# A change to a kernel

A Trainium2 kernel in raw Bass. Each change is traced through the code before it is run; then its result is given, and at the end why.

## The inputs

From the reference program:

~~~python
kernel_name = 'mk_hybrid_d1_jaxref_r8_b0eea7'
~~~

The reference program's inputs, by name, type and shape:

~~~text
L0_attn_a_x: float32 [4, 1024, 128]
L0_attn_a_Wv: float32 [128, 256]
L0_attn_a_bv: float32 [256]
L0_attn_a_Wg: float32 [128, 256]
L0_attn_a_bg: float32 [256]
L0_attn_a_Win: float32 [128, 128]
L0_attn_a_bin_: float32 [128]
L0_attn_a_Wout: float32 [256, 128]
L0_attn_a_bout: float32 [128]
L0_attn_a_g_qq: float32 [128]
L0_attn_a_b_qq: float32 [128]
L0_attn_a_g_qk: float32 [128]
L0_attn_a_b_qk: float32 [128]
L0_attn_a_g_lq: float32 [128]
L0_attn_a_b_lq: float32 [128]
L0_attn_a_g_lk: float32 [128]
L0_attn_a_b_lk: float32 [128]
L0_attn_b_q_w: float32 [16, 64, 128]
L0_attn_b_q_b: float32 [16, 1, 64]
L0_attn_b_k_w: float32 [16, 64, 128]
L0_attn_b_k_b: float32 [16, 1, 64]
L0_attn_b_v_w: float32 [16, 64, 128]
L0_attn_b_v_b: float32 [16, 1, 64]
L0_attn_b_l_w: float32 [128, 1024]
L0_attn_b_l_b: float32 [1, 128]
L0_ffn_Wr: float32 [128, 8]
L0_ffn_W1: float32 [8, 128, 512]
L0_ffn_b1: float32 [8, 512]
L0_ffn_W2: float32 [8, 512, 128]
L0_ffn_b2: float32 [8, 128]
~~~

## The kernel

This version passes the check below. Parts that the changes do not touch are left out, as marked.

~~~python
from contextlib import ExitStack
import concourse.bass as bass
from concourse import mybir
F32 = mybir.dt.float32
F32R = mybir.dt.float32r
BF16 = mybir.dt.bfloat16
U32 = mybir.dt.uint32
I32 = mybir.dt.int32
ALU = mybir.AluOpType
ACT = mybir.ActivationFunctionType
X_AXIS = mybir.AxisListType.X
P = 128
B = 4
S = 1024
T = S // P
HALF = 512
# ... lines 17 to 20 left out
CAP = int(S / E * 1.25)
HID = 512
HC = HID // P
SLOTS = E * CAP
ST = SLOTS // P
HEADS = 16
HD = 64
PAIRS = HEADS // 2
# ... lines 29 to 31 left out
WQ, WQ2, WK, WV = 0, P, 2 * P, 3 * P
def bass_hybrid(nc, x, wv, bv, wg, win, wout, bout, cols_a, wr, w1, b1, w2, b2, wqkv, bqk, bvv, wl, bl, out):
    with ExitStack() as keep:
        def sb(name, shape, dt=F32, stack=keep):
            return stack.enter_context(nc.sbuf_tensor(name, shape, dt))
        def sem(name):
            return keep.enter_context(nc.semaphore(name))
        bank = keep.enter_context(nc.psum_tensor("bank", [P, 8, HALF], F32))
        xres = sb("xres", [P, B * T, P])
        xhat = sb("xhat", [P, T, P])
        xhat_r = sb("xhat_r", [P, T, P])
# ... lines 43 to 60 left out
        before = sb("before", [P, P], BF16)
# ... lines 62 to 67 left out
        wl_sb = sb("wl_sb", [P, PAIRS, P])
        bqk_sb = sb("bqk_sb", [P, PAIRS, 3])
        bvv_sb = sb("bvv_sb", [P, PAIRS, P])
        wqkv_sb = sb("wqkv_sb", [P, PAIRS, 4 * P])
        xslots = nc.dram_tensor("xslots", [B * SLOTS, P], F32, kind="Internal").ap()
        owners = nc.dram_tensor("owners", [B * SLOTS, 2], F32, kind="Internal").ap()
        yslots = nc.dram_tensor("yslots", [B * SLOTS, P], F32, kind="Internal").ap()
# ... lines 75 to 98 left out
        f_sub, f_exp, f_m, f_idx = sem("f_sub"), sem("f_exp"), sem("f_m"), sem("f_idx")
        f_kept = sem("f_kept")
        f_plc = sem("f_plc")
        f_xs, f_ha, f_ya, f_ys = (sem(n) for n in ("f_xs", "f_ha", "f_ya", "f_ys"))
        f_sc, f_ld, f_st, f_comb = (sem(n) for n in ("f_sc", "f_ld", "f_st", "f_comb"))
# ... lines 104 to 111 stand in the diff
        c_ctx = [sem("c_ctx0"), sem("c_ctx1")]
        c_out, c_res = sem("c_out"), sem("c_res")
        m_xhat, m_tr, m_xT = (sem(n) for n in ("m_xhat", "m_tr", "m_xT"))
        g_full, g_free, g_xhat, g_exp, g_chosen, g_idx = (sem(n) for n in ("g_full", "g_free", "g_xhat", "g_exp", "g_chosen", "g_idx"))
        g_sc, g_ld, g_st, g_comb = (sem(n) for n in ("g_sc", "g_ld", "g_st", "g_comb"))
        g_ga = [sem("g_ga0"), sem("g_ga1")]
        g_late = sem("g_late")
# ... lines 119 to 124 left out
        def hold(engine, s, value):
            engine.wait_ge(s, value)
            engine.sem_inc(waits, 1)
# ... lines 128 to 138 left out
        per_row = {
# ... lines 140 to 143 left out
            f_xs: 3, f_ha: E, f_ya: E, f_ys: 3, f_ld: 16, f_st: 16, f_comb: 2 * T,
# ... lines 145 to 147 left out
        def shift_vector(v, step, c0, done, n=T):
# ... lines 149 to 208 left out
        def last_norm_vector(v, step):
# ... lines 210 to 213 left out
            v.wait_ge(g_sc, 256 * B)
# ... lines 215 to 231 left out
        def xT_lo_vector(v, row):
            for h in range(2):
                c = slice(h * HALF, (h + 1) * HALF)
                v.wait_ge(la_hi, 2 * row + h + 1)
                nc.vector.tensor_tensor(xT_lo[:, c], xT[:, c], xT_hi[:, c].bitcast(F32), ALU.subtract).then_inc(la_lo, 1)
# ... lines 237 to 250 left out
        def route_turn_scalar(a, k, bk):
            for h in range(2):
                a.wait_ge(lf_tr, 2 * k + h + 1)
                nc.scalar.activation(xT_r[:, h * HALF:(h + 1) * HALF], bank[:, bk + h, :], ACT.Copy).then_inc(lf_xT, 1)
        def cols(i, n=P):
            return slice(i * n, (i + 1) * n)
# ... lines 257 to 272 left out
        row_ring = sb("row_ring", [P, B, 2 * T], U32, stack=stage_f)
        row_s = sb("row_s", [P, 2, T], U32, stack=stage_f)
# ... lines 275 to 278 left out
        yg = sb("yg", [P, 2, T, P], stack=stage_f)
        POS_A, POS_F = (5, HALF - T * E), (1, 0)
        TR = [(2, 0, 4), (3, 4, 8), (4, 8, ST)]
# ... lines 282 to 304 left out
        AHEAD = [(0, 0, 4), (1, 4, 8), (0, 8, ST)]
# ... lines 306 to 386 left out
        def first_norm_scalar(a):
            def beside(e):
                if e == E:
                    for h in range(2):
                        c = slice(h * HALF, (h + 1) * HALF)
                        a.wait_ge(m_tr, h + 1)
                        nc.scalar.activation(xT[:, c], bank[:, LN_MAIN + h, :], ACT.Copy).then_inc(m_xT, 1)
# ... lines 394 to 397 left out
        def slots_scalar(a, m, places):
            for i, (bk, lo, hi) in enumerate(places):
                a.wait_ge(f_str, 3 * m + i + 1)
                nc.scalar.activation(xsT[:, lo * P:hi * P], bank[:, bk, 0:(hi - lo) * P], ACT.Copy).then_inc(f_xs, 1)
        def slots_ahead_scalar(a, m, parts):
            for i in parts:
                bk, lo, hi = AHEAD[i]
                a.wait_ge(f_str, 3 * m + i + 1)
                nc.scalar.activation(xsT[:, lo * P:hi * P], bank[:, bk, 0:(hi - lo) * P], ACT.Copy).then_inc(f_xs, 1)
# ... lines 407 to 443 left out
        def logits_vector(v, step, m, bk):
# ... lines 445 to 447 left out
            nc.vector.tensor_tensor(lg[:], logits, over_e(nmax[:]), ALU.subtract).then_inc(f_sub, 1)
# ... lines 449 to 480 left out
        def place_gpsimd(p, step, m):
# ... lines 482 to 498 left out
            nc.gpsimd.tensor_copy(row_s[:], skip[:]).then_inc(f_idx, 1)
# ... lines 500 to 511 left out
        def first_answers_vector(v, step):
            def add(k, t):
                nc.vector.scalar_tensor_tensor(out=row_of(0, t), in0=yg[:, k, t, :], scalar=wtok_ring[:, 0, k * T + t:k * T + t + 1],
                                               in1=row_of(0, t), op0=ALU.mult, op1=ALU.add).then_inc(f_comb, 1)
            for q in range(4):
                v.wait_ge(f_gq[q], 64)
                for k in range(2):
                    if k == 1:
                        v.wait_ge(f_comb, 2 * T + 4 * q + 2)
                    for t in (2 * q, 2 * q + 1):
                        add(k, t)
                v.wait_ge(f_comb, 2 * T + 4 * q + 4)
                stats_vector(v, step, T, 0, (2 * q, 2 * q + 1))
        def scatter(p, m, tiles):
            for c in tiles:
                k, t = c // T, c % T
                nc.gpsimd.indirect_dma_start(out=xslots[:, :], out_offset=bass.IndirectOffsetOnAxis(ap=row_s[:, k, t:t + 1], axis=0),
                                             in_=route_rows(m - 1)[:, t, :], in_offset=None,
                                             bounds_check=B * SLOTS - 1, oob_is_err=False).then_inc(f_sc, 16)
# ... lines 531 to 562 left out
        def gather(p, step, m, b):
# ... lines 564 to 567 left out
            for q in range(4):
                for k in range(2):
                    beside_expert(p, 11 + 2 * q + k)
                    for t in (2 * q, 2 * q + 1):
                        nc.gpsimd.indirect_dma_start(out=yg[:, k, t, :], out_offset=None, in_=yslots[:, :],
                                                     in_offset=bass.IndirectOffsetOnAxis(ap=row_g[:, k, t:t + 1], axis=0),
                                                     bounds_check=B * SLOTS - 1, oob_is_err=False).then_inc(f_gq[q], 16)
        def load_slots(sp, m, b):
            hold(sp, f_st, 16 * m)
            hold(sp, f_sc, 256 * m)
            sp.dma_start(slots_sb[:], xslots[bass.ds(b * SLOTS, SLOTS), :].rearrange("(i p) c -> p i c", p=P)).then_inc(f_ld, 16)
        def store_slots(sp, m, b):
            hold(sp, f_ys, 3 * (m + 1))
            sp.dma_start(yslots[bass.ds(b * SLOTS, SLOTS), :].rearrange("(i p) c -> p i c", p=P), slots_sb[:]).then_inc(f_st, 16)
# ... lines 582 to 603 left out
        def a_tensor(pe, row, route=None, places=None, turn=False, slots=None):
# ... lines 605 to 695 left out
        def a_scalar(a, row, route=None, turn=False):
            r = row + 1
            for h in range(2):
                a.wait_ge(a_xproj, 2 * r + h + 1)
                nc.scalar.activation(base[:, cols(h, HALF)], bank[:, 1 - h, :], ACT.Silu, bias=ca[:, 2:3]).then_inc(a_xs, 1)
# ... lines 701 to 706 left out
            nc.scalar.activation(lqT[:], base[:], ACT.Identity, bias=ca[:, 8:9], scale=ca[:, 7:8]).then_inc(a_lq, 1)
# ... lines 708 to 714 left out
            for h in range(2):
                a.wait_ge(a_u, 2 * r + h + 1)
                nc.scalar.activation(relu_m[:, cols(h, HALF)], relu_m[:, cols(h, HALF)], ACT.Square).then_inc(a_usq, 1)
# ... lines 718 to 735 left out
        def a_vector(v, step, row, route=None, places=None):
# ... lines 737 to 754 left out
            for i, (dst, c) in enumerate(((lkT, 9), (qkT, 5), (qqT, 3))):
                nc.vector.tensor_scalar(dst[:], base[:], ca[:, c:c + 1], ca[:, c + 1:c + 2], ALU.mult, ALU.add).then_inc(a_feat, 1)
# ... lines 757 to 781 left out
            for h in range(2):
                v.wait_ge(a_usq, 2 * r + h + 1)
                nc.vector.tensor_tensor(attnT[:, cols(h, HALF)], relu_m[:, cols(h, HALF)], attnT[:, cols(h, HALF)],
# ... lines 785 to 799 left out
            for e in range(EH):
                if e == 1 and row == 1:
                    a_stats_vector(v, step, 3)
                for h in range(2):
                    v.wait_ge(a_o, 4 * r + 2 * e + h + 1)
                    nc.vector.tensor_tensor(gateT[:, e, cols(h, HALF)], bank[:, (2 if e == 0 else 0) + h, :],
                                            gateT[:, e, cols(h, HALF)], ALU.mult).then_inc(a_gated, 1)
# ... lines 807 to 811 left out
                xT_lo_vector(v, row + 1)
            if route is not None:
                choose_vector(v, step, route + 1)
            if row == B - 1:
# ... lines 816 to 828 stand in the diff
        ctxT = [sb(f"ctxT{i}", [P, S], stack=stage_c) for i in range(2)]
        xTs = [xT, sb("xT1", [P, S], stack=stage_c)]
        SC = [(0, 1), (2, 3)]
        CX = (4, 5)
        PJ = (6, 7)
        FIRST_PJ = (7, 6, 5, 2, 4, 5)
        STEPS = PAIRS * T
        LAST = B * STEPS - 1
        NPAIRS = B * PAIRS
        def rows(h):
            return slice(h * HD, (h + 1) * HD)
# ... lines 840 to 851 left out
        LONG = ("lg", "down")
        CHUNK = {}
        for b in range(B):
            for s, (kind, i) in sorted(chunks_of(b).items()):
# ... lines 856 to 861 stand in the diff
            if pi == 0 and k == 0:
                pe.wait_ge(load_c, 48)
            if pi == 0 and k < 2:
                pe.wait_ge(m_xT, k + 1)
# ... lines 866 to 874 stand in the diff
                    for h in range(2):
                        ins = nc.tensor.matmul(bank[rows(h), bk, cols(t)], xT_c[:, cols(8 * (k - 4) + 2 * t + h, HD)],
                                               wqkv_sb[:, row, WV:WV + P], start=True, stop=True)
            ins.then_inc(c_proj, 1)
        def split(g):
            return g not in CHUNK and not (g - 1 in CHUNK and CHUNK[g - 1][1] in ("lg", "pos"))
        def pj_bank(g):
            if split(g):
                return bank[:, PJ[0]:PJ[0] + 2, 0:HALF // 2]
            return bank[:, PJ[0], :].rearrange("p (b c) -> p b c", c=HALF // 2)
        def project_piece(g, r, first, t):
            pi, k = g // T + 1, g % T
# ... lines 887 to 897 stand in the diff
                ins = nc.tensor.matmul(bank[rows(h), bk, cols(i)], xT_c[rows(r), cols(8 * (k - 4) + 2 * t + h, HD)],
                                       wqkv_sb[rows(r), row, WV:WV + P], start=first and i == 0, stop=not first and i == n - 1)
            return ins
        def out_piece(g, r, first, t):
            pi, k = g // T - 1, g % T - 6
            bk, i, n = (PJ[0] + t // 2, t % 2, 2) if split(g) else (PJ[0], t, 4)
            for h in range(2):
                ins = nc.tensor.matmul(bank[rows(h), bk, cols(i)], ctxT[pi % 2][rows(r), cols(8 * k + 2 * t + h, HD)],
                                       wl_sb[rows(r), pi % PAIRS, :], start=first and i == 0, stop=not first and i == n - 1)
            return ins
        def pj_piece(g, r, first, t):
            return project_piece(g, r, first, t) if g % T < 6 else out_piece(g, r, first, t)
        def pj_done(g):
            return c_proj if g % T < 6 else c_out
        def out_tensor(pe, pi, n, bk):
            if n == 0:
                for half in range(2):
                    pe.wait_ge(c_ctx[half], pi + 1)
            for t in range(4):
                for h in range(2):
                    ins = nc.tensor.matmul(bank[rows(h), bk, cols(t)], ctxT[pi % 2][:, cols(8 * n + 2 * t + h, HD)], wl_sb[:, pi % PAIRS, :],
                                           start=True, stop=True)
            ins.then_inc(c_out, 1)
        def out_vector(v, pi, n, src):
            b = pi // PAIRS
            v.wait_ge(c_out, 2 * pi + n + 1)
            if n == 0:
                v.wait_ge(c_res, 2 * pi)
            xr = xres[:, b * T + 4 * n:b * T + 4 * n + 4, :]
# ... lines 927 to 967 stand in the diff
                ins = nc.tensor.matmul(bank[rows(h), CX[n], :], vsc[s][rows(r), rows(h)], prob[g % 3][h][rows(r), cols(n, HALF)],
                                       start=(j == 0 and first), stop=(j == T - 1 and not first))
            return ins
        def context_low(pe, g):
# ... lines 972 to 974 left out
            elif pi > 0:
# ... lines 976 to 983 left out
        def score_max(v, g, h):
            s = g % 2
            v.wait_ge(c_qk, 2 * g + h + 1)
            nc.vector.tensor_reduce(nmx[:, 2 * s + h:2 * s + h + 1], bank[:, SC[h][0]:SC[h][0] + 2, :],
                                    mybir.AxisListType.XY, ALU.max, negate=True).then_inc(c_max, 1)
        def score_exp(a, g):
# ... lines 990 to 992 left out
            for h in range(2):
                a.wait_ge(c_max, 2 * g + h + 1)
                nc.scalar.activation(prob[g % 3][h][:].rearrange("p (n c) -> p n c", c=HALF), bank[:, SC[h][0]:SC[h][0] + 2, :],
                                     ACT.Exp, bias=nmx[:, 2 * s + h:2 * s + h + 1],
                                     accum_out=zsum[:, 2 * s + h:2 * s + h + 1]).then_inc(c_exp, 1)
        def scale_v(v, step, g):
# ... lines 999 to 1003 left out
            nc.vector.tensor_tensor(vsc[s][:].rearrange("p (h c) -> p h c", c=HD),
                                    vst[pi % 2][:, j, :].rearrange("p (h c) -> p h c", c=HD),
                                    zinv[:, 2 * s:2 * s + 2].unsqueeze(2).to_broadcast([P, 2, HD]), ALU.mult).then_inc(c_vs, 1)
        def ctx_low_vector(v, pi):
# ... lines 1008 to 1010 left out
            nc.vector.tensor_copy(ctxT[pi % 2][:, cols(0, HALF)], bank[:, CX[0], :]).then_inc(c_ctx[0], 1)
        def ctx_high_scalar(a, pi):
# ... lines 1013 to 1015 left out
            nc.scalar.activation(ctxT[pi % 2][:, cols(1, HALF)], bank[:, CX[1], :], ACT.Copy).then_inc(c_ctx[1], 1)
        def pj_wait(pe, pi, j):
            if j == 0 and (pi + 1) % PAIRS == 0:
                pe.wait_ge(g_free, chunk_at(pi // PAIRS, 29) + 1)
            if j == 6:
                for half in range(2):
                    pe.wait_ge(c_ctx[half], pi)
            if j == 0 and pi >= 2:
                pe.wait_ge(c_res, 2 * (pi - 1))
            elif j == 0 and pi == 0:
                pe.wait_ge(c_hi, 2)
            elif j == 0:
                pe.wait_ge(c_pev, 2 * (pi + 1))
            elif j < 5:
                pe.wait_ge(c_hi, 4 * (pi + 1) + j)
# ... lines 1031 to 1057 left out
        def chunk_piece(pe, g, r, first, q):
# ... lines 1059 to 1097 left out
            if last:
                ins.then_inc(g_half if first else g_full, 1)
        def chunk_scalar(a, g):
            b = g // STEPS
            n, kind, i = CHUNK[g]
            src = bank[:, PJ[1], :]
# ... lines 1104 to 1110 left out
            if kind == "xr":
                nc.scalar.activation(xT_r[:, cols(i, HALF)], src, ACT.Copy).then_inc(g_free, 1)
            elif kind == "ln":
                nc.scalar.activation(xTs[(b + 1) % 2][:, cols(i, HALF)], src, ACT.Copy).then_inc(g_free, 1)
            elif kind == "slots":
                lo, hi = TR[i][1:]
                nc.scalar.activation(xsT[:, lo * P:hi * P], src[:, 0:(hi - lo) * P], ACT.Copy).then_inc(g_free, 1)
            elif kind == "answers":
                lo, hi = TR[i][1:]
# ... lines 1120 to 1127 left out
            else:
                nc.scalar.activation(yT[:, cols(i, CAP)], src[:, 0:CAP], ACT.Identity, bias=b2_sb[:, i:i + 1]).then_inc(g_free, 1)
# ... lines 1130 to 1139 left out
        def newton_vector(v, step, c0, rounds, first, n=T):
# ... lines 1141 to 1152 left out
        def xhat_vector(v, c0, b, xh, half, done, count=1):
# ... lines 1154 to 1157 left out
        def c_norm_vector(v, step, b, piece):
# ... lines 1159 to 1167 left out
            elif piece < 7:
                if b == 1:
                    v.wait_ge(m_xT, 2)
# ... lines 1171 to 1177 left out
        def f_norm_vector(v, step, b, piece):
            fb, c0 = (b - 1) % B, 0
            if piece < 2:
                if b > 0:
                    v.wait_ge(c_res, 2 * (PAIRS * b - 1) + 1 + piece)
# ... lines 1183 to 1189 left out
            else:
                if b > 0:
                    v.wait_ge(g_sc, 256 * b)
# ... lines 1193 to 1195 left out
        def f_route_vector(v, step, b, piece):
            fb, bk = (b - 1) % B, PJ[1]
# ... lines 1198 to 1205 left out
            if piece == 0:
                v.wait_ge(g_full, n_lg + 1)
                step.then(nc.vector.tensor_reduce(nmax[:], logits, X_AXIS, ALU.max))
                nc.vector.tensor_tensor(lg[:], logits, over_e(nmax[:]), ALU.subtract).then_inc(g_free, 1)
# ... lines 1210 to 1220 left out
            elif piece == 3:
# ... lines 1222 to 1225 left out
                step.then(nc.vector.tensor_tensor(rowmat[:], tmp[:], rowbase[:, fb:fb + 1, :].to_broadcast([P, T, E]), ALU.add))
                step.done(nc.vector.tensor_tensor(oh_row[:], oh[:], rowmat[:].unsqueeze(1).to_broadcast([P, 2, T, E]), ALU.mult))
                step.then(nc.vector.tensor_tensor(oh_kept[:], oh[:], keepmat[:].unsqueeze(1).to_broadcast([P, 2, T, E]), ALU.mult))
            else:
                step.done(nc.vector.tensor_reduce(rowf[:], oh_row[:], X_AXIS, ALU.add))
                step.then(nc.vector.tensor_reduce(kept[:], oh_kept[:], X_AXIS, ALU.add))
                step.done(nc.vector.tensor_copy(row_ring[:, fb, :], rowf[:].rearrange("p k t -> p (k t)")))
                step.then(nc.vector.tensor_scalar(skip[:], kept[:], -SKIPPED, SKIPPED, ALU.mult, ALU.add))
                step.done(nc.vector.tensor_tensor(wtok_ring[:, fb, :], ptop[:].rearrange("p k t -> p (k t)"),
                                                  kept[:].rearrange("p k t -> p (k t)"), ALU.mult))
                nc.vector.tensor_tensor(row_s[:], rowf[:], skip[:], ALU.add).then_inc(g_idx, 1)
        def f_combine_vector(v, step, b, k, tiles):
            fb = (b - 2) % B
            if b < B or k == 0:
                v.wait_ge(g_ga[k], 16 * T * b)
            elif tiles[0] == 0:
                v.wait_ge(g_ga[k], 16 * (T * b - T // 2))
            else:
                v.wait_ge(g_late, 16 * (T // 2))
# ... lines 1245 to 1248 left out
            for t in tiles:
                c = k * T + t
                nc.vector.scalar_tensor_tensor(out=row_of(fb, t), in0=yg[:, k, t, :], scalar=wtok_ring[:, fb, c:c + 1], in1=row_of(fb, t),
                                               op0=ALU.mult, op1=ALU.add).then_inc(g_comb, 1)
        def first_combine_vector(v, step, fb, k, tiles):
            v.wait_ge(*((f_ga[k], 16 * T) if fb == 1 else (f_gb[k], 16 * T)))
            if k == 0:
# ... lines 1256 to 1262 stand in the diff
                                               op0=ALU.mult, op1=ALU.add).then_inc(f_comb, 1)
        COMBINE_AT = 36
        COMBINE_0 = {5: (1, 0, 0, 4), 6: (1, 0, 4, 8), 14: (1, 1, 0, 4), 15: (1, 1, 4, 8),
                     43: (2, 0, 0, 4), 46: (2, 0, 4, 8), 52: (2, 1, 0, 4), 55: (2, 1, 4, 8)}
        def side_vector(v, step, g):
            b, s = g // STEPS, g % STEPS
            if b == 0 and s in COMBINE_0:
                fb, k, lo, hi = COMBINE_0[s]
                first_combine_vector(v, step, fb, k, range(lo, hi))
            if b > 0 and COMBINE_AT <= s < COMBINE_AT + 2 * T:
                k, t = divmod(s - COMBINE_AT, T)
# ... lines 1274 to 1284 left out
        def c_tensor(pe):
# ... lines 1286 to 1289 left out
            for h in range(2):
                scores(pe, 0, h)
            for k in range(4, 6):
                project(pe, 0, k, FIRST_PJ[k])
            for h in range(2):
                scores(pe, 1, h)
# ... lines 1296 to 1381 left out
            pe.wait_ge(c_res, 2 * (NPAIRS - 1))
            pe.wait_ge(g_free, len(CHUNK))
            for n in range(2):
                out_tensor(pe, NPAIRS - 1, n, PJ[n])
            slots_tensor(pe, B, slots_sb, TR[:2] + [(0, *TR[2][1:])])
        def c_scalar(a):
            for k in range(4):
                qk_evac(a, 0, k, bank[:, FIRST_PJ[k], :].rearrange("p (b c) -> p b c", c=HALF // 2))
            score_exp(a, 0)
            score_exp(a, 1)
            for g in range(LAST + 1):
# ... lines 1393 to 1395 left out
                if 1 <= j < 5 and pi < NPAIRS - 1:
# ... lines 1397 to 1401 left out
                if g < LAST - 1:
                    score_exp(a, g + 2)
            ctx_high_scalar(a, NPAIRS - 1)
        def c_vector(v, step):
            v.wait_ge(load_c, 48)
# ... lines 1407 to 1414 stand in the diff
            scale_v(v, step, 0)
            for g in range(LAST + 1):
                pi, j = g // T, g % T
                if g < LAST - 1:
                    score_max(v, g + 2, 0)
                if g < LAST:
                    scale_v(v, step, g + 1)
                if g < LAST - 1:
                    score_max(v, g + 2, 1)
                side_vector(v, step, g)
                if j in (4, 5) and pi < NPAIRS - 1:
                    v_evac(v, pi + 1, j, pj_bank(g))
                if j == T - 1:
                    ctx_low_vector(v, pi)
                if j >= 6 and pi > 0:
                    out_vector(v, pi - 1, j - 6, pj_bank(g))
# ... lines 1431 to 1440 stand in the diff
        def store_third(sp, h):
            hold(sp, g_comb, 2 * T * B - 4 * (1 - h))
# ... lines 1443 to 1460 stand in the diff
                    if b == 0:
                        hold(sp, f_st, 16 * B)
                    else:
                        hold(sp, g_st, 16 * b)
                    hold(sp, g_sc, 256 * (b + 1))
                    sp.dma_start(slots_sb[:], xslots[slots, :].rearrange("(i p) c -> p i c", p=P)).then_inc(g_ld if b < B - 1 else f_ld, 16)
                if s == 63 and b < B - 1:
                    hold(sp, g_free, chunk_at(b, 62) + 1)
                    sp.dma_start(yslots[slots, :].rearrange("(i p) c -> p i c", p=P), slots_sb[:]).then_inc(g_st, 16)
                if s == COMBINE_AT + 2 * T + 1 and b >= 2:
                    hold(sp, g_comb, 2 * T * b)
# ... lines 1472 to 1491 stand in the diff
                hold(p, f_h, E * m + (4, 5, 7, 8)[i])
            elif i < 6:
# ... lines 1494 to 1536 stand in the diff
        oh_t = [sb(f"oh{t}", [P, SLOTS], F32R, stack=stage_p) for t in range(T)]
        stage_p.close()
        owns = sb("owns", [P, ST, S], F32R, stack=stage_t)
        answers = sb("answers", [P, ST, 2 * P], F32R, stack=stage_t)
        owner = sb("owner", [P, 2, T, 2], stack=stage_t)
        slot_owner = sb("slot_owner", [P, ST, 2], stack=stage_t)
        token_no = sb("token_no", [P, S], stack=stage_t)
# ... lines 1544 to 1546 left out
        def split_last(p, step):
            hold(p, lf_xhat, 2 * B)
            for h in range(2):
                t = slice(4 * h, 4 * h + 4)
                nc.gpsimd.tensor_copy(xh_hi[:, t, :], xhat_r[:, t, :]).then_inc(t_hi, 1)
                p.wait_ge(t_hi, h + 1)
                nc.gpsimd.tensor_tensor(xh_lo[:, t, :], xhat_r[:, t, :], xh_hi[:, t, :].bitcast(F32), ALU.subtract).then_inc(t_lo, 1)
            for k in range(2):
                step.done(nc.gpsimd.iota(owner[:, k, :, 0], [[P, T]], base=0, channel_multiplier=1, allow_small_or_imprecise_dtypes=True))
            nc.gpsimd.iota(token_no[:], [[1, S]], base=0, channel_multiplier=0, allow_small_or_imprecise_dtypes=True).then_inc(t_hi, 1)
        def owners_gpsimd(p, step):
# ... lines 1558 to 1560 left out
            for k in range(2):
                for t in range(T):
                    if k == 1 and t in (4, 6):
                        hold(p, f_h, E * (B + 1) + t // 2)
                    nc.gpsimd.indirect_dma_start(out=owners[:, :], out_offset=bass.IndirectOffsetOnAxis(ap=row_s[:, k, t:t + 1], axis=0),
                                                 in_=owner[:, k, t, :], in_offset=None,
                                                 bounds_check=B * SLOTS - 1, oob_is_err=False).then_inc(t_own, 16)
        def spread_vector(v, step, m, b):
# ... lines 1569 to 1586 left out
            v.wait_ge(g_sc, 256 * B)
            nc.vector.tensor_tensor(row_s[:], rowf[:], skip[:], ALU.add).then_inc(f_idx, 1)
# ... lines 1589 to 1597 left out
        TR_LAST = [(0, 0, 4), (1, 4, 7), (2, 7, ST)]
        ANSWERS = (3, 4, 5, 6)
        def answers_scalar(a, m, parts):
            a.wait_ge(t_ld, 16)
            for n in parts:
                bk, lo, hi = TR_LAST[n]
                a.wait_ge(f_ytr, 3 * m + n + 1)
                for i in range(lo, hi):
                    nc.scalar.activation(answers[:, i, 0:P], bank[:, bk, cols(i - lo)], ACT.Copy, scale=slot_owner[:, i, 1:2]).then_inc(t_ahi, 1)
# ... lines 1607 to 1611 left out
        def answers_vector(v, parts):
            for n in parts:
                bk, lo, hi = TR_LAST[n]
                v.wait_ge(t_ahi, hi)
                for i in range(lo, hi):
                    nc.vector.scalar_tensor_tensor(out=answers[:, i, P:2 * P], in0=bank[:, bk, cols(i - lo)], scalar=slot_owner[:, i, 1:2],
                                                   in1=answers[:, i, 0:P].bitcast(F32), op0=ALU.mult, op1=ALU.subtract).then_inc(t_alo, 1)
        def answers_turn_tensor(pe, n):
            bk, lo, hi = TR_LAST[n]
# ... lines 1621 to 1687 left out
        def _(sp):
# ... lines 1689 to 1691 left out
            for dst, src in ((wa_sb[:, 0:P], win), (wa_sb[:, WG:WVA], wg), (wa_sb[:, WVA:], wv)):
                sp.dma_start(dst, src).then_inc(load_w, 16)
# ... lines 1694 to 1706 left out
            sp.dma_start(wqkv_sb[:], wqkv).then_inc(load_c, 16)
# ... lines 1708 to 1711 left out
            for m, dst in ((2, slots2), (3, slots3)):
# ... lines 1713 to 1716 left out
                sp.dma_start(dst, xslots[(m - 1) * SLOTS:m * SLOTS, :].rearrange("(i p) c -> p i c", p=P)).then_inc(f_ld, 16)
# ... lines 1718 to 1721 left out
            sp.dma_start(slot_owner[:], owners[(B - 1) * SLOTS:B * SLOTS, :].rearrange("(i p) c -> p i c", p=P)).then_inc(t_ld, 16)
# ... lines 1723 to 1732 left out
        def _(p):
# ... lines 1734 to 1763 left out
            nc.gpsimd.tensor_tensor(wa_lo[:], wa_sb[:], wa_hi[:].bitcast(F32), ALU.subtract).then_inc(a_split, 1)
# ... lines 1765 to 1767 left out
            for slots, i in [(d, i) for d in (xslots, yslots) for i in range(B * ST // T)]:
                nc.gpsimd.dma_start(slots[i * S:(i + 1) * S, :].rearrange("(t p) c -> p t c", p=P), xhat_r[:]).then_inc(zeroed, 16)
            nc.gpsimd.dma_start(owners.rearrange("(p i) c -> p (i c)", p=P), xhat_r[:, 0, 0:B * SLOTS * 2 // P]).then_inc(zeroed, 16)
# ... lines 1771 to 1781 left out
            nc.gpsimd.tensor_copy(row_s[:], skip[:]).then_inc(f_idx, 1)
            hold(p, f_idx, 4)
            for i in range(8):
                beside_expert(p, 3 + i)
                scatter(p, 3, [2 * i, 2 * i + 1])
            gather(p, step, 1, 0)
# ... lines 1788 to 1794 stand in the diff
            nc.scalar.activation(warm[:], warm[:], ACT.Silu).then_inc(warmed, 1)
            a.wait_ge(load_w, 48)
            nc.scalar.activation(wa_hi[:], wa_sb[:], ACT.Copy).then_inc(a_split, 1)
            a.wait_ge(la_warm, 1)
            xhat_scalar(N_MAIN[0], 0, xhat, 1, la_half)
# ... lines 1800 to 1903 left out
~~~

## The check

Each version is built for the chip and then run in the instruction-level simulator with its race detector on. The run must end, and the outputs must be finite and agree with the reference within bounds. A version can fail by a data race, a semaphore race, a deadlock, NaN or inf, wrong values, a read of memory that it has not written, or a refusal by the build. The simulator fills memory that was never written with NaN and refuses most reads of bytes that still belong to an earlier tile. The race detector takes semaphore waits and drains, with what follows from them, as order. Queue order serves between TensorE's matmuls and transposes, except in the row-tile case below; on another engine it does not order a compute instruction's write after an earlier compute instruction's read, whatever the distance. It also counts as data races, when nothing orders them, two engines on one PSUM bank and 32-partition quadrant, reads included; two matmuls from different row tiles of one tiling mode into one bank and quadrant; and two Pool instructions in which different Q7 cores both read or both write the same 16 partitions, the cores being counted from each operand's start partition. A wait on an engine's compute instruction covers its earlier compute instructions. Most reads of SBUF or PSUM bytes last written under another tensor's name are refused, padding included.

## Change 1, to the kernel above

~~~diff
--- before.py
+++ after.py
@@ -104,8 +104,8 @@
         f_ga = [sem("f_ga0"), sem("f_ga1")]
         f_gq = [sem(f"f_gq{q}") for q in range(4)]
         f_gb = [sem("f_gb0"), sem("f_gb1")]
-        c_dup = [sem("c_dup0"), sem("c_dup1")]
-        c_first, c_second = ([sem(f"{n}{h}") for h in range(2)] for n in ("c_first", "c_second"))
+        c_dup, c_dup2 = ([sem(f"{n}{h}") for h in range(2)] for n in ("c_dup", "c_dup2"))
+        c_short, c_split = sem("c_short"), sem("c_split")
         c_proj, c_hi, c_pev = (sem(n) for n in ("c_proj", "c_hi", "c_pev"))
         c_low, c_high, c_phalf, g_half = sem("c_low"), sem("c_high"), sem("c_phalf"), sem("g_half")
         c_qk, c_max, c_exp, c_vs, c_av = (sem(n) for n in ("c_qk", "c_max", "c_exp", "c_vs", "c_av"))
@@ -816,13 +816,13 @@
                 a_residual_vector(v, row)
         stage_a.close()
         stage_c = ExitStack()
-        qst = [sb(f"q{i}", [P, S], stack=stage_c) for i in range(2)]
-        kst = [sb(f"k{i}", [P, S], stack=stage_c) for i in range(2)]
-        kst2 = [sb(f"ks{i}", [P, S], stack=stage_c) for i in range(2)]
+        qk = [sb(f"qk{i}", [P, HALF], stack=stage_c) for i in range(2)]
+        q_hi = [sb(f"q_hi{i}", [P, S], F32R, stack=stage_c) for i in range(2)]
+        q_lo = [sb(f"q_lo{i}", [P, S], F32R, stack=stage_c) for i in range(2)]
+        k_hi, k_lo, ks_hi, ks_lo = (sb(n, [P, S], F32R, stack=stage_c) for n in ("k_hi", "k_lo", "ks_hi", "ks_lo"))
         vst = [sb(f"v{i}", [P, T, P], stack=stage_c) for i in range(2)]
         prob = [[sb(f"prob{i}{h}", [P, S], stack=stage_c) for h in range(2)] for i in range(3)]
         vsc = [sb(f"vsc{i}", [P, P], stack=stage_c) for i in range(2)]
-        yg2 = sb("yg2", [P, 2, T, P], stack=stage_c)
         nmx = sb("nmx", [P, 4], stack=stage_c)
         zsum = sb("zsum", [P, 4], stack=stage_c)
         zinv = sb("zinv", [P, 4], stack=stage_c)
@@ -856,6 +856,8 @@
                 CHUNK[b * STEPS + s] = (len(CHUNK), kind, i)
         def chunk_at(b, s):
             return CHUNK[b * STEPS + s][0]
+        QK_PART = ((WK, 0), (WQ, 0), (WQ2, 1), (WK, 1))
+        QK_BIAS = ((2, 1.0), (0, HD ** -0.5), (1, HD ** -0.5), (2, 1.0))
         def project(pe, pi, k, bk):
             b, row = pi // PAIRS, pi % PAIRS
             xT_c = xTs[b % 2]
@@ -866,9 +868,9 @@
             elif row == 0 and k == 0:
                 pe.wait_ge(g_free, chunk_at(b - 1, 29) + 1)
             if k < 4:
-                c = (WK, WK, WQ, WQ2)[k]
+                c, half = QK_PART[k]
                 for h in range(2):
-                    ins = nc.tensor.matmul(bank[rows(h), bk, :], wqkv_sb[:, row, c + h * HD:c + (h + 1) * HD], xT_c[:, cols(k % 2, HALF)],
+                    ins = nc.tensor.matmul(bank[rows(h), bk, :], wqkv_sb[:, row, c + h * HD:c + (h + 1) * HD], xT_c[:, cols(half, HALF)],
                                            start=True, stop=True)
             else:
                 for t in range(4):
@@ -887,11 +889,11 @@
             b, row = pi // PAIRS, pi % PAIRS
             xT_c = xTs[b % 2]
             if k < 4:
-                c = (WK, WK, WQ, WQ2)[k]
+                c, half = QK_PART[k]
                 n = HALF // 2 if split(g) else HALF
                 for h in range(2):
                     ins = nc.tensor.matmul(bank[rows(h), PJ[0] + t, 0:n], wqkv_sb[rows(r), row, c + h * HD:c + (h + 1) * HD],
-                                           xT_c[rows(r), k % 2 * HALF + t * n:k % 2 * HALF + (t + 1) * n], start=first, stop=not first)
+                                           xT_c[rows(r), half * HALF + t * n:half * HALF + (t + 1) * n], start=first, stop=not first)
                 return ins
             bk, i, n = (PJ[0] + t // 2, t % 2, 2) if split(g) else (PJ[0], t, 4)
             for h in range(2):
@@ -927,41 +929,63 @@
             xr = xr.rearrange("p (b t) c -> p b t c", b=2)
             nc.vector.tensor_tensor(xr, src.rearrange("p b (t c) -> p b t c", c=P), xr, ALU.add).then_inc(c_res, 1)
         def qk_evac(a, pi, k, src):
-            row, par = pi % PAIRS, pi % 2
-            if pi == 0 and k == 2:
+            n, row = 4 * pi + k, pi % PAIRS
+            if n == 1:
                 a.wait_ge(c_bias, 1)
+            if n > 1:
+                a.wait_ge(c_split, n - 1)
             a.wait_ge(c_proj, 6 * pi + k + 1)
-            dst = (kst if k < 2 else qst)[par][:, cols(k % 2, HALF)].rearrange("p (b c) -> p b c", c=HALF // 2)
-            c, scale = ((2, 1.0), (2, 1.0), (0, HD ** -0.5), (1, HD ** -0.5))[k]
+            dst = qk[n % 2][:].rearrange("p (b c) -> p b c", c=HALF // 2)
+            c, scale = QK_BIAS[k]
             nc.scalar.activation(dst, src, ACT.Identity, bias=bqk_sb[:, row, c:c + 1], scale=scale).then_inc(c_hi, 1)
+        def short_parts(pi, k):
+            hi, lo = (q_hi[pi % 2], q_lo[pi % 2]) if k in (1, 2) else (k_hi, k_lo)
+            c = cols(QK_PART[k][1], HALF)
+            return hi[:, c], lo[:, c]
+        def split_vector(v, k):
+            hi, lo = short_parts(0, k)
+            full = qk[k % 2][:]
+            v.wait_ge(c_hi, k + 1)
+            nc.vector.tensor_copy(hi, full).then_inc(c_short, 1)
+            v.wait_ge(c_short, k + 1)
+            nc.vector.tensor_tensor(lo, full, hi.bitcast(F32), ALU.subtract).then_inc(c_split, 1)
+        def split_gpsimd(p, pi, k):
+            n = 4 * pi + k
+            hi, lo = short_parts(pi, k)
+            full = qk[n % 2][:]
+            p.wait_ge(c_hi, n + 1)
+            if k == 0:
+                p.wait_ge(c_qk, 2 * (T * (pi - 1) + T // 2))
+            elif k == 3:
+                p.wait_ge(c_qk, 2 * T * pi)
+            nc.gpsimd.tensor_copy(hi, full).then_inc(c_short, 1)
+            p.wait_ge(c_short, n + 1)
+            nc.gpsimd.tensor_tensor(lo, full, hi.bitcast(F32), ALU.subtract).then_inc(c_split, 1)
         def v_evac(v, pi, k, src):
             v.wait_ge(c_proj, 6 * pi + k + 1)
             nc.vector.tensor_tensor(vst[pi % 2][:, 4 * (k - 4):4 * (k - 3), :].rearrange("p (b t) c -> p b t c", b=2),
                                     src.rearrange("p b (t c) -> p b t c", c=P),
                                     bvv_sb[:, pi % PAIRS, :].unsqueeze(1).unsqueeze(1).to_broadcast([P, 2, 2, P]), ALU.add).then_inc(c_pev, 1)
-        def score_part(pe, g, h, half):
+        def scores(pe, g, h):
             pi, j = g // T, g % T
-            if half == 0 and j == 0:
+            if j == 0:
                 if h == 0:
-                    pe.wait_ge(c_hi, 4 * (pi + 1))
-                if pi == 0:
-                    pe.wait_ge(c_first[h], 16)
-                else:
-                    pe.wait_ge(c_dup[h], 16 * pi)
-            if half == 0 and g == T // 2:
-                pe.wait_ge(c_second[h], 16)
-            if half == 0 and g > 0:
+                    pe.wait_ge(c_split, 4 * pi + 3)
+                pe.wait_ge(c_dup[h], 32 * (pi + 1))
+                if g == 0 and h == 1:
+                    pe.wait_ge(c_hi, 4)
+            if j == T // 2:
+                if h == 0:
+                    pe.wait_ge(c_split, 4 * pi + 4)
+                pe.wait_ge(c_dup2[h], 32 * (pi + 1))
+            if g > 0:
                 pe.wait_ge(c_exp, 2 * g + h - 1)
-            r, n = rows(half), (h + half) % 2
-            kk = (kst2 if n else kst)[pi % 2]
-            for c in range(2):
-                ins = nc.tensor.matmul(bank[rows(c), SC[h][n], :], kk[r, cols(2 * j + c, HD)], qst[pi % 2][r, cols(n, HALF)],
-                                       start=True, stop=True)
-            if half == 1:
-                ins.then_inc(c_qk, 1)
-        def scores(pe, g, h):
-            for half in range(2):
-                score_part(pe, g, h, half)
+            for m, (k, ks, q) in enumerate(((k_hi, ks_hi, q_hi), (k_hi, ks_hi, q_lo), (k_lo, ks_lo, q_hi))):
+                for half in range(2):
+                    r, n = rows(half), (h + half) % 2
+                    ins = nc.tensor.matmul(bank[:, SC[h][n], :], (ks if n else k)[r, cols(j)], q[pi % 2][r, cols(n, HALF)],
+                                           start=(m == 0), stop=(m == 2))
+            ins.then_inc(c_qk, 1)
         def context_part(pe, g, r, n, first):
             j, s = g % T, g % 2
             for h in range(2):
@@ -1256,7 +1280,7 @@
                 step.wait()
             else:
                 v.wait_ge(f_comb, 2 * T * (fb + 1) + T)
-            src = yg if fb == 1 else yg2
+            src = yg
             for t in tiles:
                 c = k * T + t
                 nc.vector.scalar_tensor_tensor(out=row_of(fb, t), in0=src[:, k, t, :], scalar=wtok_ring[:, fb, c:c + 1], in1=row_of(fb, t),
@@ -1407,8 +1431,11 @@
             bq = bqk_sb[:, :, 0:2]
             nc.vector.tensor_scalar(bq, bq, HD ** -0.5, None, ALU.mult).then_inc(c_bias, 1)
             c_norm_vector(v, step, 0, 7)
-            for h in range(2):
-                score_max(v, 0, h)
+            for k in range(3):
+                split_vector(v, k)
+            score_max(v, 0, 0)
+            split_vector(v, 3)
+            score_max(v, 0, 1)
             for h in range(2):
                 v_evac(v, 0, 4 + h, bank[:, FIRST_PJ[4 + h], :].rearrange("p (b c) -> p b c", c=HALF // 2))
                 score_max(v, 1, h)
@@ -1431,10 +1458,12 @@
             for n in range(2):
                 out_vector(v, NPAIRS - 1, n, bank[:, PJ[n], :].rearrange("p (b c) -> p b c", c=HALF // 2))
             hold(v, c_res, 2 * NPAIRS)
-        def k_swap(sp, pi):
-            hold(sp, c_hi, 4 * pi + 2)
-            for h in range(2):
-                sp.dma_start(kst2[pi % 2][rows(1 - h), :], kst[pi % 2][rows(h), :]).then_inc(c_dup[h], 16)
+        def k_swap(sp, pi, half):
+            c = cols(half, HALF)
+            hold(sp, c_split, 4 * pi + (4 if half else 1))
+            for h in range(2):
+                for dst, src in ((ks_hi, k_hi), (ks_lo, k_lo)):
+                    sp.dma_start(dst[rows(1 - h), c].bitcast(F32), src[rows(h), c].bitcast(F32)).then_inc((c_dup2 if half else c_dup)[h], 16)
         def store_out(sp, b):
             sp.dma_start(out[b * S:(b + 1) * S, :].rearrange("(t p) c -> p t c", p=P),
                          xres[:, b * T:(b + 1) * T, :]).then_inc(stored, 16)
@@ -1443,18 +1472,14 @@
             r = slice((B - 2) * S + h * HALF, (B - 2) * S + (h + 1) * HALF)
             sp.dma_start(out[r, :].rearrange("(t p) c -> p t c", p=P),
                          xres[:, (B - 2) * T + 4 * h:(B - 2) * T + 4 * h + 4, :]).then_inc(stored, 16)
-        def first_swap(sp):
-            for half, done in enumerate((c_first, c_second)):
-                hold(sp, c_hi, 1 + half)
-                for h in range(2):
-                    sp.dma_start(kst2[0][rows(1 - h), cols(half, HALF)], kst[0][rows(h), cols(half, HALF)]).then_inc(done[h], 16)
         def c_sync(sp):
-            first_swap(sp)
+            for half in range(2):
+                k_swap(sp, 0, half)
             store_slots(sp, 3, 2)
             for g in range(LAST + 1):
                 b, s, pi, j = g // STEPS, g % STEPS, g // T, g % T
-                if j == 2 and pi < NPAIRS - 1:
-                    k_swap(sp, pi + 1)
+                if j in (2, 6) and pi < NPAIRS - 1:
+                    k_swap(sp, pi + 1, j // 4)
                 fb = (b - 1) % B
                 slots = slice(fb * SLOTS, (fb + 1) * SLOTS)
                 if s == 31:
@@ -1472,20 +1497,15 @@
                     store_out(sp, b - 2)
         def paced(p, g, h=1):
             hold(p, c_qk, 2 * min(g + 3, LAST + 1) - 1 + h)
-        def first_gather(p, fb):
-            dst, done = (yg, f_ga) if fb == 1 else (yg2, f_gb)
-            hold(p, f_comb, 2 * T * 2)
+        def first_gather_ready(p, fb):
+            hold(p, f_comb, 2 * T * (fb + 1))
             hold(p, f_st, 16 * (fb + 2))
-            for k in range(2):
-                for t in range(T):
-                    c = k * T + t
-                    if fb == 2:
-                        paced(p, 31 + c)
-                    else:
-                        paced(p, 1 + c // 2, c % 2)
-                    nc.gpsimd.indirect_dma_start(out=dst[:, k, t, :], out_offset=None, in_=yslots[:, :],
-                                                 in_offset=bass.IndirectOffsetOnAxis(ap=row_ring[:, fb, c:c + 1], axis=0),
-                                                 bounds_check=B * SLOTS - 1, oob_is_err=False).then_inc(done[k], 16)
+        def first_gather(p, fb, g, c, h):
+            paced(p, g, h)
+            k, t = divmod(c, T)
+            nc.gpsimd.indirect_dma_start(out=yg[:, k, t, :], out_offset=None, in_=yslots[:, :],
+                                         in_offset=bass.IndirectOffsetOnAxis(ap=row_ring[:, fb, c:c + 1], axis=0),
+                                         bounds_check=B * SLOTS - 1, oob_is_err=False).then_inc((f_ga if fb == 1 else f_gb)[k], 16)
         def beside_last(p, i):
             m = B + 1
             if i < 4:
@@ -1494,43 +1514,58 @@
                 hold(p, f_y, E * m + 3 + i)
             else:
                 hold(p, f_ytr, 3 * m + i - 4)
-        def c_gather(p, b, ks):
-            fb = (b - 2) % B
+        def c_gather_ready(p, b):
             hold(p, f_comb, 2 * T * B)
             hold(p, g_comb, 2 * T * (b - 1))
             if b < B:
                 hold(p, g_st, 16 * b)
             else:
                 hold(p, f_st, 16 * (B + 1))
-            ga, g0 = g_ga, b * STEPS + 1
-            for k in ks:
-                for t in range(T):
-                    if b == B and t % 2 == 0:
-                        beside_last(p, (k * T + t) // 2)
-                    elif b < B:
-                        paced(p, g0 + k * T + t)
-                    c = k * T + t
-                    nc.gpsimd.indirect_dma_start(out=yg[:, k, t, :], out_offset=None, in_=yslots[:, :],
-                                                 in_offset=bass.IndirectOffsetOnAxis(ap=row_ring[:, fb, c:c + 1], axis=0),
-                                                 bounds_check=B * SLOTS - 1, oob_is_err=False).then_inc(
-                                                     g_late if b == B and k == 1 and t >= T // 2 else ga[k], 16)
-        def c_scatter(p, b):
-            hold(p, g_idx, b + 1)
-            for k in range(2):
-                for t in range(T):
-                    c = k * T + t
-                    paced(p, b * STEPS + 22 + c // 2, c % 2)
-                    nc.gpsimd.indirect_dma_start(out=xslots[:, :], out_offset=bass.IndirectOffsetOnAxis(ap=row_s[:, k, t:t + 1], axis=0),
-                                                 in_=xhat_r[:, t, :], in_offset=None,
-                                                 bounds_check=B * SLOTS - 1, oob_is_err=False).then_inc(g_sc, 16)
+        def c_gather(p, b, c):
+            fb, (k, t) = (b - 2) % B, divmod(c, T)
+            nc.gpsimd.indirect_dma_start(out=yg[:, k, t, :], out_offset=None, in_=yslots[:, :],
+                                         in_offset=bass.IndirectOffsetOnAxis(ap=row_ring[:, fb, c:c + 1], axis=0),
+                                         bounds_check=B * SLOTS - 1, oob_is_err=False).then_inc(
+                                             g_late if b == B and k == 1 and t >= T // 2 else g_ga[k], 16)
+        def last_gather(p):
+            c_gather_ready(p, B)
+            for c in range(2 * T):
+                if c % 2 == 0:
+                    beside_last(p, c // 2)
+                c_gather(p, B, c)
+        def c_scatter(p, g, c, h):
+            paced(p, g, h)
+            k, t = divmod(c, T)
+            nc.gpsimd.indirect_dma_start(out=xslots[:, :], out_offset=bass.IndirectOffsetOnAxis(ap=row_s[:, k, t:t + 1], axis=0),
+                                         in_=xhat_r[:, t, :], in_offset=None,
+                                         bounds_check=B * SLOTS - 1, oob_is_err=False).then_inc(g_sc, 16)
+        def transfers_gpsimd(p, g, h):
+            b, s = g // STEPS, g % STEPS
+            if b == 0 and 1 <= s < 9:
+                if s == 1 and h == 0:
+                    first_gather_ready(p, 1)
+                first_gather(p, 1, g, 2 * (s - 1) + h, h)
+            if b == 0 and 31 <= s < 47 and h == 1:
+                if s == 31:
+                    first_gather_ready(p, 2)
+                first_gather(p, 2, g, s - 31, h)
+            if b > 0 and 1 <= s < 17 and h == 1:
+                if s == 1:
+                    c_gather_ready(p, b)
+                paced(p, g)
+                c_gather(p, b, s - 1)
+            if 22 <= s < 30:
+                if s == 22 and h == 0:
+                    hold(p, g_idx, b + 1)
+                c_scatter(p, g, 2 * (s - 22) + h, h)
+        SPLIT_AT = {2: 0, 3: 1, 4: 2, 6: 3}
         def c_gpsimd(p):
-            first_gather(p, 1)
-            for b in range(B - 1):
-                c_scatter(p, b)
-                if b == 0:
-                    first_gather(p, 2)
-                c_gather(p, b + 1, range(2))
-            c_scatter(p, B - 1)
+            for g in range(LAST + 1):
+                pi, j = g // T, g % T
+                transfers_gpsimd(p, g, 0)
+                if j in SPLIT_AT and pi < NPAIRS - 1:
+                    split_gpsimd(p, pi + 1, SPLIT_AT[j])
+                transfers_gpsimd(p, g, 1)
         stage_c.close()
         stage_t = ExitStack()
         stage_p = ExitStack()
@@ -1788,7 +1823,7 @@
             c_gpsimd(p)
             split_last(p, step)
             owners_gpsimd(p, step)
-            c_gather(p, B, range(2))
+            last_gather(p)
         @block.scalar
         def _(a):
             a.wait_ge(magic_set, 2)
~~~

### Trace

1. The hunks in order.
 - Semaphores: `c_first`, `c_second` go; `c_dup2`, `c_short`, `c_split` come.
 - Buffers: `qst`, `kst`, `kst2` (six [P,S] F32) and `yg2` go; `qk` (2 x HALF), `q_hi`/`q_lo` (2 each) and `k_hi, k_lo, ks_hi, ks_lo` come.
 - `QK_PART`, `QK_BIAS`: the projection order becomes K half 0, Q half 0, Q half 1, K half 1.
 - `project`, `project_piece`: column halves follow the table.
 - `qk_evac` writes the `qk` ring; `split_vector`, `split_gpsimd` are new; `scores` is three F32R products.
 - `first_combine_vector` reads `yg` for both rows.
 - `c_vector` adds four splits; `k_swap` takes a half; `c_sync` calls it at j 2 and 6.
 - The Pool gathers and scatters are rewritten as a per-step loop with splits between them.

2. Space per partition. Old: 6 x 4096 + 8192 (`yg2`) = 32768 bytes. New: `qk` 4096, `q_hi`/`q_lo` 16384, four k tiles 16384, 36864 in all. Growth is 4096 bytes; the total cannot be formed from the printed lines.

3. Projection values. k=0 takes WK half 0, k=1 WQ half 0, k=2 WQ2 half 1, k=3 WK half 1. Previously k=2 was WQ with half 0 and k=3 WQ2 with half 1, so WQ2 stays with half 1. Biases: index 0 for WQ, 1 for WQ2, 2 for K. Consistent. `scores` uses `n=(h+half)%2`, rows(half): for half 1 of Q the weights are swapped by head, so k for n=1 must be `ks`, as coded.

4. Score shape. Old: two matmuls of 64 columns each, to rows(c). New: `bank[:, SC[h][n], :]` with `k[r, cols(j)]`, 64 contraction rows, 128 output columns. half 0 is row tile 0, half 1 row tile 64. They go to different banks, n=0 and n=1 for a given h. Over m the order is half 0 to bank A, half 1 to bank B, and repeat: each bank is only touched by one row tile per h. Do two different-row-tile matmuls ever meet in one bank? h=0: half 0 to bank 0, half 1 to bank 1. h=1: n=(1+half)%2, half 0 to bank 3, half 1 to bank 2. Fixed assignments; reuse follows the `c_exp` wait.

5. Accumulation. `start=(m==0)` clears a bank for 4 quadrants, and each bank holds one group. m=1 and m=2 accumulate. The operands are F32R, written by rounding `tensor_copy`/subtract outputs of F32R dtype. `ks_hi` is written by DMA with `.bitcast(F32)` on both sides, so no cast on SP. Does the builder accept F32R operands whose producer was an F32 DMA? `k_hi` already holds rounded bits; acceptance is not printed, but bitcasting is used elsewhere, as in `xT_hi[:, c].bitcast(F32)`.

6. The prologue on `c_vector`: `split_vector(v,k)` for k 0..2, waits `c_hi >= k+1`. Scalar `qk_evac(a,0,k)`: n=2 waits `c_split >= 1`, n=3 waits `c_split >= 2`. Slot n%2: n=2 reuses `qk[0]`, read by split 0's copy and subtract; `c_split` 1 covers both. Good. n=1 waits `c_bias`, since index 0 is scaled by Vector; n=0 uses index 2, unscaled. Good.

7. Prologue of the PE: `scores(0,0)` waits `c_split >= 3`, `c_dup[0] >= 32`. `k_swap(sp,0,0)` holds `c_split >= 1` and issues 2 DMAs per h, hence 32 each. `scores(0,1)` waits `c_hi >= 4`: `FIRST_PJ=(7,6,5,2,...)`, k=3 uses bank 2, which h=1 overwrites, so that evacuation must be over. h=0 writes banks 0 and 1, not in `FIRST_PJ`. Then `project(pe,0,4,4)` and `project(pe,0,5,5)`: bank 4 is fresh as far as this pair's projections go (its users before them are in left-out lines); bank 5 held k=2, evacuated at `c_hi` 3, and `c_hi >= 4` precedes. Vector's `score_max(0,0)` waits `c_qk >= 1`; that needs split 3? No, only split 2 and dup. Then split 3 waits `c_hi 4`, which waits `c_split 2`. No cycle.

8. Steady state, pi=0 projecting pair 1: pieces k=0..3 at g with j=0..3, evacuated by scalar at j 1..4 (`1 <= j < 5`). Pool splits at j = 2, 3, 4, 6. `split_gpsimd(p,1,0)`: waits `c_hi >= 5`, `c_qk >= 2*(0+4)=8`: scores of g=0..3 done, which read k columns `cols(0..3)`, half 0. Good for k_hi half 0. k=3: `c_qk >= 16`, all of pair 0. `ks` rewrites: swap half 0 holds `c_split >= 5`, which follows c_qk 8. Swap half 1 holds `c_split >= 8`, after c_qk 16. Good. The second reader of k_hi half 0 is the swap DMA itself; before the next split overwrites it, c_qk 8 of the following pair is after `scores` waited `c_dup`. Covered.

9. q writes: `q_hi[pi%2]`, pair 1 into index 1, fresh; pair 2 into index 0, last read by pair 0's scores; the k=0 split in pair 1 waited c_qk >= 2*(8+4)=24 earlier on Pool, past pair 0's 16. Covered.

10. Deadlock question: the PE runs scores two steps ahead (`score_exp(a,g+2)`). Scores for g=8 (pair 1, j=0) are issued around step g=6 and wait `c_split >= 7`: split 2, at Pool loop g=4. Pool before it: `transfers_gpsimd(p,4,0)` paced at `c_qk >= 2*7-1+0=13`, and at g=4 h=1, not before. Scores through g=6 give 14, issued at step 4. Fine. Splits 0..2 need `c_hi 7`; evac k=2 (n=6) waits `c_split >= 5`. Split 0 at Pool loop g=2, after paced(2,0): c_qk >= 9, plus loop 1's paced(1,1): 8. Fine. Split 3 at g=6 waits c_qk 16, scores g=7, issued at step 5; `transfers(6,0)` needs c_qk >= 17, the scores of g=8 h=0! Those need c_split 7 and c_dup 64, both given by splits 0..2. Then c_split 8 is needed by g=12. Fine. Evac n=8 waits `c_split >= 7`; n=9 waits 8. Fine.

11. SP order: the `c_sync` loop at j=2 holds c_split 5 and at j=6 c_split 8. Other holds in between, at s==31, s==63 and `s == COMBINE_AT + 2 * T + 1`, depend on `f_st`, `g_st`, `g_sc`, `g_free` and `g_comb`. At s=31 (j=7, b=0) SP holds `g_sc 256`: scatters at s 22..29, Pool loop up to g=29, h=1, paced c_qk 64 = scores g=31. Next swap at g=34. Scores of g=32 need pair 4's swap half 0, issued at g=26 on SP, earlier. Fine. At s=63, `g_free chunk_at(62)+1`: a scalar evac at step 62 or 63; next swap at g=66 is needed by scores g=72. Fine.

12. Pool first gathers at s=1: `first_gather_ready(p,1)` holds `f_comb >= 2*T*2` and `f_st >= 48`. `store_slots(sp,3,2)` gives f_st 48 after the swaps of pair 0; SP does those first, and they depend only on the prologue. f_comb 32 is work before the phase. For fb=2: `f_comb >= 48`, meaning fb=1 combines done: `COMBINE_0` s=5,6,14,15. That protects `yg` as the single buffer. Pool waits at s=31, combines ended at s=15. `f_st >= 64`: `store_slots(sp,3,2)` must bring `f_st` to 64, as 16*(m+1)=64 in its numbering. Fine.

13. Combines of fb=2 at s=43 need f_gb[0] >= 128: gathers c=0..7 at s=31..38, paced c_qk >= 2*(38+3)=82. Fine. At s=52 c up to 15 at s=46. Then `c_gather_ready(p,1)` at step 65 holds `f_comb >= 64`, reached at s=55. Steps b>0: combines at s 36..51, gathers 1..16; `g_comb >= 16*(b-1)`. Consistent.

14. Pool interleaving with DMA: splits on Pool write `k_hi` while the hi copy is read by the subtract, after `p.wait_ge(c_short, n+1)`. c_short has two incrementers, Vector 1..4 then Pool 5..; Pool's 5 waits c_hi 5, i.e. evac n=4 waited c_split 3. Could Pool's c_short or c_split increment meet Vector's fourth? Pool split 0 also waits `c_qk >= 8`: scores g=1 onward need c_exp 1... but does anything pass through Vector's split 3? `scores(pe,1,1)` needs c_exp >= 2, which needs `score_max(0,1)`, queued on Vector after split 3; its own increment covers earlier Vector instructions. So all four Vector increments precede. On c_split, evac n=5 waits 4 likewise ordered.

15. Pool against Pool across Q7 cores: copy and subtract both start at partition 0, so cores match, and a wait separates them. Split n+1's copy reads `qk[(n+1)%2]` and writes another tile; the subtract n reads `qk[n%2]` in the same partitions by the same core, no mismatch. Slot space of `stage_c`: freed `stage_a` bytes could be overlaid and new tiles are written before being read. `k_hi` at j: half 0 written by split 0 and half 1 by split 3 before `c_split 4*pi+4` at j=4. `ks` half 1 waits c_dup2 32.

16. Forecast: the riskiest new access is the rewrite of `k_hi` half 0 under scores still reading it, closed by `p.wait_ge(c_qk, 2 * (T * (pi - 1) + T // 2))`. What remains is the unformed space total and builder acceptance of the F32R bitcast DMA. The version is expected to pass.

Verdict before the run: it passes the check (chance of passing: 73 in 100).

### Result

The version passed the check. It also gave the right result on a Trainium2 chip.

## Why change 1 passed

A near version failed with a data race:

~~~text
PsumBankConflict: PSUM bank conflict (core 0): PE WRITE(bank) and the earlier Activation READ(bank) both use PSUM bank 6, partitions 0-31, and nothing orders them: the earlier instruction is Activation instruction #276 and engine PE is only synchronized with Activation instructions through #275.
Prior Instruction I-2911 : ACT Activation wait:S[m_tr]>=2 out=[dt.float32@xT_set+512:[[1024, 128], [1, 512]]] in=[dt.float32@bank_set+3072:[[4096, 128], [1, 512]], 0, 1, 0] func=ActivationFunctionType.Copy  update:S[m_xT]++1
[cut]
~~~

From that version to this one:

~~~diff
--- before.py
+++ after.py
@@ -864,6 +864,6 @@
             if pi == 0 and k == 0:
                 pe.wait_ge(load_c, 48)
-            if pi == 0 and k % 2 == 0:
-                pe.wait_ge(m_xT, k // 2 + 1)
+            if pi == 0 and k < 2:
+                pe.wait_ge(m_xT, k + 1)
             elif row == 0 and k == 0:
                 pe.wait_ge(g_free, chunk_at(b - 1, 29) + 1)
@@ -973,4 +973,6 @@
                     pe.wait_ge(c_split, 4 * pi + 3)
                 pe.wait_ge(c_dup[h], 32 * (pi + 1))
+                if g == 0 and h == 1:
+                    pe.wait_ge(c_hi, 4)
             if j == T // 2:
                 if h == 0:
~~~

The easiest break is the first pair's `project` for k=1. The new `QK_PART` makes it `(WQ, 0)`, so its data come only from the first half of xT. Counting data alone, `m_xT` at 1 would seem enough.

The bank is the other reason to wait. `FIRST_PJ = (7, 6, 5, 2, 4, 5)` puts k=1 in bank 6. The Scalar copy from `bank[:, LN_MAIN + h, :]` into the second half of xT, the one with `m_xT` as its update, reads bank 6: the message shows input offset 3072 = 6 x 512, output offset 512 and `m_tr` >= 2.

The passing kernel keeps `if pi == 0 and k < 2` with `pe.wait_ge(m_xT, k + 1)`, so k=1 waits for both copies. The near version waited only when `k % 2 == 0`: 1 at k=0 and 2 at k=2, nothing at k=1. Its message reports PE writing bank 6 beside Activation #276, with PE synchronized only through #275. The PE instruction is not named; likely it is the k=1 matmul, and #275 likely the first copy.

The rule is the checker's, one engine pair on one bank and quadrant, reads included. The Trainium skill's PSUM page says a TensorE write against a ScalarE read raises a collision error on trn2. The near version on a chip is not run.

The trace in hindsight. The outcome was reached without the deciding place: no step examined the `m_xT` wait or bank 6.

Step 7 came nearest, checking banks 0, 1, 2, 4 and 5; its "bank 4 is fresh" rests on left-out lines.

Step 12 is false in "gives f_st 48": by the numbering of `load_slots`, whose m=3 call would hold 48, the store with m=3 brings `f_st` to 64, as the same step later says. The earlier stores are left out.

Step 15 is false in "writes another tile" for splits 1 and 2: both write `q_hi[pi % 2]`, in different halves.

The result settles the space total of step 2 and the F32R bitcast DMA of step 5. The counts in steps 8 to 11, 13 and 14 hold on recount.

To carry over. When a change reorders which data half each projection reads, check every kept wait for the PSUM bank it also frees, not only for the data it delivers.
